# A change to a kernel

A Trainium2 kernel in raw Bass. Each change is traced through the code before it is run; then its result is given, and at the end why.

## The inputs

From the reference program:

~~~python
kernel_name = 'mk_xattn_ffn_d1_seqx_r4_236a9b'
_drawn_inputs = setup_inputs
def setup_inputs(seed: int=0):
    np.random.seed(seed)
    _w = jnp.asarray
    def _rec_inputs():
        import jax
        import jax.numpy as jnp
        _rk = jax.random.key(seed)
        x = -0.0002928 + 1 * jax.random.normal(jax.random.fold_in(_rk, 1), (2, 1024, 256), jnp.float32)
        _lenS = 1024 - jax.random.randint(jax.random.fold_in(_rk, 7), (2,), 0, max(1, 1024 // 4) + 1, jnp.int32)
        _lenS2 = 154 - jax.random.randint(jax.random.fold_in(_rk, 8), (2,), 0, max(1, 154 // 4) + 1, jnp.int32)
        _ctx_1024P = jax.random.normal(jax.random.fold_in(_rk, 11), (2, 16, 256), jnp.float32)
        _ctx_1024c = jax.random.dirichlet(jax.random.fold_in(_rk, 511), 0.3 * jnp.ones((16,), jnp.float32), (2, 154))
        _ctx_1024t = jnp.einsum('bsk,bkd->bsd', _ctx_1024c, _ctx_1024P)
        _ctx_1024t = _ctx_1024t * jax.lax.rsqrt(jnp.mean(jnp.square(_ctx_1024t)) + 1e-12) * 0.953939
        ctx_1024 = 0.000227908 + 0.99994 * (_ctx_1024t + 0.3 * jax.random.normal(jax.random.fold_in(_rk, 611), (2, 154, 256), jnp.float32))
        return (x, ctx_1024)
    x, ctx_1024 = _rec_inputs()
    def _L0_xattn_setup():
        import jax, jax.numpy as jnp
        import numpy as np
        HEADS = 16
        key = jax.random.key(seed)
        ks = jax.random.split(key, 6)
        b, n, m, dim = (2, 512, 128, 256)
        s = dim ** (-0.5)
        return {'x': jax.random.normal(ks[0], (b, n, dim), jnp.float32), 'mem': jax.random.normal(ks[1], (b, m, dim), jnp.float32), 'Wq': jax.random.normal(ks[2], (dim, dim), jnp.float32) * s, 'Wkv': jax.random.normal(ks[3], (dim, 2 * dim), jnp.float32) * s, 'Wout': jax.random.normal(ks[4], (dim, dim), jnp.float32) * s, 'bout': jnp.zeros((dim,), jnp.float32)}
    _L0_xattn_all = _L0_xattn_setup()
    _L0_xattn_in = {k: v for k, v in _L0_xattn_all.items() if k in ('Wq', 'Wkv', 'Wout', 'bout')}
    del _L0_xattn_all
    def _L0_ffn_setup():
        import jax, jax.numpy as jnp
        import numpy as np
        key = jax.random.key(seed)
        k0, k1, k2, k3 = jax.random.split(key, 4)
        B, S, D, F, E = (8, 512, 256, 512, 8)
        x = jax.random.normal(k0, (B, S, D), dtype=jnp.float32)
        Wg = jax.random.normal(k1, (D, E), dtype=jnp.float32) * 0.02
        W1 = jax.random.normal(k2, (E, D, F), dtype=jnp.float32) * 0.02
        W2 = jax.random.normal(k3, (E, F, D), dtype=jnp.float32) * 0.02
        return {'x': x, 'Wg': Wg, 'W1': W1, 'W2': W2}
    _L0_ffn_all = _L0_ffn_setup()
    _L0_ffn_in = {k: v for k, v in _L0_ffn_all.items() if k in ('Wg', 'W1', 'W2')}
    del _L0_ffn_all
    return {'x': x, 'ctx_1024': ctx_1024, 'L0_xattn_Wq': _L0_xattn_in['Wq'], 'L0_xattn_Wkv': _L0_xattn_in['Wkv'], 'L0_xattn_Wout': _L0_xattn_in['Wout'], 'L0_xattn_bout': _L0_xattn_in['bout'], 'L0_ffn_Wg': _L0_ffn_in['Wg'], 'L0_ffn_W1': _L0_ffn_in['W1'], 'L0_ffn_W2': _L0_ffn_in['W2']}
def setup_inputs(seed=0):
    import zlib
    import numpy as np
    out = dict(_drawn_inputs(seed))
    spreads = {'L0_xattn_bout': (0.0, 0.1)}
    factors = {'L0_ffn_Wg': 4.095, 'L0_ffn_W1': 3.907, 'L0_ffn_W2': 3.83}
    for name, (base, spread) in spreads.items():
        noise = np.random.default_rng([zlib.crc32(name.encode()), seed]).standard_normal(out[name].shape)
        drawn = base * np.exp(spread * noise) if base else spread * noise
        out[name] = jnp.asarray(drawn.astype(out[name].dtype))
    for name, factor in factors.items():
        out[name] = (out[name] * factor).astype(out[name].dtype)
    return out
~~~

## The kernel

This version passes the check below. Parts that the changes do not touch are left out, as marked.

~~~python
from contextlib import ExitStack
import concourse.bass as bass
from concourse import mybir
F32 = mybir.dt.float32
BF16 = mybir.dt.bfloat16
I32 = mybir.dt.int32
U32 = mybir.dt.uint32
U16 = mybir.dt.uint16
ALU = mybir.AluOpType
ACT = mybir.ActivationFunctionType
AX = mybir.AxisListType
P = 128
NB = 2
S = 1024
M = 154
D = 256
KT = D // P
H = 16
HD = D // H
NG = 4
GH = H // NG
J = M + S
JT = -(-J // P)
JP = JT * P
QT = S // P
T = NB * S
TT = T // P
E = 8
# ... lines 29 to 31 left out
NS = (T + E * (P - 1)) // P + 1
# ... lines 33 to 42 left out
XRING = 6
NST = 3
NS = -(-NS // RING) * RING
NS_MOST = (T // P + E // 2) // RING * RING
NOWHERE = 1 << 20
KROWS = NPROD * HD
SROWS = KROWS + 2
VC = 32
# ... lines 51 to 56 left out
STEPS = []
# ... lines 58 to 64 left out
NSTEP = len(STEPS)
# ... lines 66 to 80 left out
        c0 = c
# ... lines 82 to 87 left out
LAST = NB * NG - 1
def xattn_ffn(nc, x, ctx, Wq, Wkv, Wout, bout, Wg, W1, W2, out, rows_d, qd, kd, sums_d, recs_d, force_shift=False):
    es = ExitStack()
    with es:
        def sb(name, shape, dt=F32):
# ... lines 93 to 99 stand in the diff
        VN = NB * JT * D
# ... lines 101 to 107 stand in the diff
        c0 = GH * QT * 3
        mrow = piece_f[:, c0:c0 + GH * QT].rearrange("p (h q) -> p h q", h=GH)
        c0 += GH * QT
        shift = piece_f[:, c0:c0 + GH * QT].bitcast(BF16).rearrange("p (q h c) -> p q h c", q=QT, h=GH)
        c0 += GH * QT
        shiftT = piece_f[0:2 * GH, c0:c0 + S // 2].bitcast(BF16)
        mid = sb("mid", [P, NB * NG * S])
        xcT = mid[:, 0:NB * KT * JP].rearrange("p (b k n) -> p b k n", b=NB, k=KT)
        pk = mid[:, 0:NB * KT * S].rearrange("p (b k n) -> p b k n", b=NB, k=KT)
        raw = mid[:, NB * KT * S:NB * KT * S + S]
        den = mid[:, NB * KT * S + S:NB * KT * S + 2 * S]
        xn2a = mid[:, NB * KT * S + 2 * S:NB * KT * S + 2 * S + QT * D].rearrange("p (t n) -> p t n", t=QT)
        c0 = NB * KT * JP
        bias = mid[:, c0:c0 + D]
# ... lines 122 to 127 stand in the diff
        flat_t = sb("pbuf", [P, TT * XW])
        flat = flat_t[:, :]
        pbuf = flat[:, 0:2 * GH * S].rearrange("p (a h n) -> p a h n", a=2, h=GH)
        xn = flat[:, 0:TT * D].rearrange("p (t n) -> p t n", t=TT)
        xn2b = flat[:, 0:QT * D].rearrange("p (t n) -> p t n", t=QT)
        ctx_sb = flat[:, TT * D:TT * D + NB * 2 * D].rearrange("p (b t n) -> p b t n", b=NB, t=2)
        WK0 = TT * D
        c0 = WK0 + NB * 2 * D
        wq_sb = flat[:, c0:c0 + KT * D].rearrange("p (k n) -> p k n", k=KT)
        c0 += KT * D
# ... lines 138 to 144 stand in the diff
        tri = sb("tri", [P, P], BF16)
        heads = sb("heads", [P, P])
        same_e = sb("same_e", [P, P], BF16)
        prev_e = sb("prev_e", [P, P], BF16)
        before = sb("before", [P, P], BF16)
# ... lines 150 to 155 left out
        stats = sb("stats", [P, TT, 6])
        mv = sb("mv", [P, TT, 2])
        ve = sb("ve", [P, TT])
        rstd = sb("rstd", [P, TT])
# ... lines 160 to 168 left out
        ps = es.enter_context(nc.psum_tensor("ps", [P, 4096], F32))
        def bank(i):
            return ps[:, 512 * i:512 * i + 512]
# ... lines 172 to 186 left out
        w2_small = sem("w2_small")
# ... lines 188 to 193 left out
        dve_step = sem("dve_step")
# ... lines 195 to 198 left out
        tr_done = sem("tr_done")
        proj_ready = sem("proj_ready")
# ... lines 201 to 215 left out
        exp_done = sem("exp_done")
# ... lines 217 to 227 left out
        scaled = sem("scaled")
# ... lines 229 to 231 left out
        on_done = sem("on_done")
        back_ready = sem("back_ready")
        back_done = sem("back_done")
        wo_ready = sem("wo_ready")
        x1_done = sem("x1_done")
        xn2s_done = sem("xn2s_done")
# ... lines 238 to 247 stand in the diff
        pt_ready = sem("pt_ready")
# ... lines 249 to 278 left out
        def jobs_of(b):
            q = [[("q", b, m, n0, 512) for n0 in range(0, S, 512)] for m in range(KT)]
            k = [[("k", b, m, a, z - a) for (a, z) in ((0, M), (M, M + 512), (M + 512, J))] for m in range(KT)]
            v = [("v", b, t) for t in range(0, JT, 2)]
            flip = [[("t", b, q4, c) for c in range(KT)] for q4 in range(2)]
            if b == 0:
# ... lines 285 to 292 stand in the diff
            return bank((jn - len(JOBS)) % NBK)
        def flipped(b, end):
            return b * (1 + 2 * KT) + 1 + (KT * (min(end - M - 1, S - 1) // 512 + 1) if end > M else 0)
        QK = [n for n, j in enumerate(JOBS) if j[0] in "qk"]
        TR = [n for n, j in enumerate(JOBS) if j[0] in "tc"]
        VJ = [n for n, j in enumerate(JOBS) if j[0] == "v"]
        PER_HALF = 5
        PER_B = PER_HALF * KT
# ... lines 301 to 317 left out
        xT_sb = [work(D) for _ in range(2)]
# ... lines 319 to 333 stand in the diff
        route = [[v_st[i][:, :, :, :].rearrange("p t h c -> p (t h c)"), 0] for i in range(2)]
        route.append([flat[:, 2 * QT * D:2 * QT * D + JT * GH * VC], 0])
        def rwork(i, n):
            buf, at = route[i]
# ... lines 338 to 360 left out
        r_max = rwork(1, TT)
# ... lines 362 to 400 left out
        same_s = sb("same_s", [P, P], BF16)
# ... lines 402 to 408 stand in the diff
        def _(sp):
            xr = x.rearrange("b (t p) d -> p (b t) d", p=P)
            n = TT // 4
            for i in range(4):
                sp.dma_start(xres[:, i * n:(i + 1) * n, :], xr[:, i * n:(i + 1) * n, :]).then_inc(x_in[i], 16)
# ... lines 414 to 422 stand in the diff
                             ones_b[0:SROWS - KROWS, None, :].broadcast_to([SROWS - KROWS, GH * JP // P, P])).then_inc(ones_rows, 16)
                sp.dma_start(q_st[i][KROWS:SROWS, :, :].rearrange("p h n -> p (h n)").rearrange("p (a n) -> p a n", n=P),
                             zeros_b[0:SROWS - KROWS, None, :].broadcast_to([SROWS - KROWS, GH * S // P, P])).then_inc(ones_rows, 16)
            def store_pieces(i0, i1):
                for i in range(i0, i1):
                    kind, b, m, n0, w = JOBS[QK[i]]
# ... lines 429 to 473 left out
            def spread(g):
# ... lines 475 to 480 left out
                for r in range(GH):
                    at = GH * HD * pa + HD * r
# ... lines 483 to 486 left out
            for g in range(2 * NG - 1):
# ... lines 488 to 501 left out
                elif g == 4:
                    second_weights(range(0, E_EARLY))
            sp.wait_ge(v_in, 2 * NG)
            second_weights(range(E_EARLY, E))
            rd = rows_d.rearrange("(t p) n -> p t n", p=P)
# ... lines 507 to 517 stand in the diff
            fl = sp.value_load(more[0:1, 0:1], min_val=0, max_val=1)
# ... lines 519 to 521 left out
        @blk.gpsimd
# ... lines 523 to 528 stand in the diff
                                    base=0, pattern=[[-1, P]], channel_multiplier=1).then_inc(ident_made, 1)
# ... lines 530 to 571 left out
            def scale(g):
                b, k, at = g // NG, g % NG // 2, GH * HD * (g % 2)
                pool.wait_ge(v_in, min(g + 3, 2 * NG))
                pool.wait_ge(packed, 16 * GH * (g + 1))
                pool.wait_ge(den_in, 16 * GH * (g + 1))
                nc.gpsimd.tensor_tensor(pk[at:at + GH * HD, b, k, :], pk[at:at + GH * HD, b, k, :], den[at:at + GH * HD, :],
                                        ALU.mult).then_inc(scaled, 1)
                pool.wait_ge(scaled, g + 1)
            for g in range(2 * NG - 1):
                if g + 2 < 2 * NG:
                    pool.wait_ge(pv_done, (g + 1) * NSTEP + 2)
                    load_v(g % 2, (g + 2) // NG, (g + 2) % NG // 2)
# ... lines 584 to 590 stand in the diff
                                        bounds_check=T - 1, oob_is_err=False).then_inc(xs_in[k % XRING], 16)
# ... lines 592 to 612 left out
        def _(act):
# ... lines 614 to 619 left out
            act.dma_start(ctx_sb[0:M - P, :, 1, :], ctx[:, P:M, :].rearrange("b p d -> p b d")).then_inc(ctx_in, 16)
# ... lines 621 to 623 left out
            def square(i):
                w = JOBS[QK[i]][4]
                act.wait_ge(hi_done, i + 1)
                if i >= NSQ:
# ... lines 628 to 634 stand in the diff
                if job[0] == "t":
                    q4, k = job[2], job[3]
                    nc.scalar.copy(xcT[:, b, k, M + 512 * q4:M + 512 * q4 + 512], bk).then_inc(tr_done, 1)
# ... lines 638 to 643 stand in the diff
                    nc.scalar.copy(v_all[:, b, job[2]:job[2] + 2, :], bk.rearrange("p (t n) -> p t n", t=2)).then_inc(vcopy_done, 1)
                else:
                    w, sl = job[4], nqk % NPIECES
                    if nqk >= NPIECES:
                        act.wait_ge(qk_out[sl], 16 * (nqk // NPIECES))
                    nc.scalar.copy(piece[:, sl, 0, 0:w], bk[:, 0:w]).then_inc(hi_done, 1)
# ... lines 650 to 674 left out
            def take_raw(n, half):
# ... lines 676 to 679 left out
                else:
                    act.wait_ge(pv_done, 2 * NG * NSTEP + 2)
                nc.scalar.copy(raw[:, 512 * half:512 * half + 512], o_ps[:, 512 * half:512 * half + 512]).then_inc(last_raw, 1)
            def take_back(n, half):
                act.wait_ge(back_ready, n + 1)
                nc.scalar.copy(pk[GH * HD:P, 1, 1, 512 * half:512 * half + 512],
                               bank(BACK[half])[GH * HD:P, :]).then_inc(back_done, 1)
            def root2(n, t, w):
                act.wait_ge(ve2_done, n + 1)
                nc.scalar.activation(rstd[:, t:t + w], ve[:, t:t + w], ACT.Sqrt).then_inc(sqrt2_done, 1)
# ... lines 690 to 723 stand in the diff
            act.sem_inc(fg_done, 2)
# ... lines 725 to 729 left out
                                     accum_out=cnt_a[:, 0:1]).then_inc(acnt_done, 1)
# ... lines 731 to 736 stand in the diff
            nc.scalar.activation(warm[:, 4:5], ones_b[0:1, 0:1], ACT.Gelu)
# ... lines 738 to 741 left out
            def ffn_w(k):
                e = act.value_load(r_texp[0:1, k:k + 1], min_val=0, max_val=E - 1)
                act.wait_ge(fh_ready, k + 1)
                nc.scalar.copy(w1c_sb[k % 2], w1_sb[:, bass.ds(e * (KT * F), KT * F)]).then_inc(fw_done, 1)
# ... lines 746 to 753 left out
            def tiles(k0, k1):
# ... lines 755 to 767 left out
        def _(pe):
            pe.sem_inc(exp_done, NST)
# ... lines 770 to 772 left out
            def free_bank(jn):
                if jn in VJ:
                    pe.wait_ge(vcopy_done, VJ.index(jn) + 1)
                elif jn in TR:
# ... lines 777 to 782 stand in the diff
                pe.wait_ge(flag_done, b + 1)
                return pe.value_load(flag[0:1, b:b + 1], min_val=0, max_val=1)
            for jn, job in enumerate(JOBS):
                b, bk = job[1], job_bank(jn)
                if jn == len(JOBS) - 1:
# ... lines 788 to 790 left out
                if job[0] == "t":
                    q4, k = job[2], job[3]
                    for i in range(4):
                        pe.wait_ge(xn_done, b * QT + 4 * q4 + i + 1)
                        last = nc.tensor.transpose(bk[:, i * P:(i + 1) * P],
                                                   xn[:, b * QT + 4 * q4 + i, k * P:(k + 1) * P], ident[:, :])
                elif job[0] == "c":
                    pe.wait_ge(ident_made, 2)
                    pe.wait_ge(ctx_in, 32)
                    for k in range(KT):
                        nc.tensor.transpose(bk[:, k * M:k * M + P], ctx_sb[:, b, 0, k * P:(k + 1) * P], ident[:, :])
                        last = nc.tensor.transpose(bk[:, k * M + P:k * M + M],
                                                   ctx_sb[0:M - P, b, 1, k * P:(k + 1) * P], ident[0:M - P, 0:M - P])
                elif job[0] == "v":
                    t = job[2]
                    pe.wait_ge(w_in, 32)
                    pe.wait_ge(pad_done, 1)
                    pe.wait_ge(tr_done, flipped(b, (t + 2) * P))
                    for i in range(2):
# ... lines 810 to 815 stand in the diff
                    for m in range(KT):
                        for c in range(2):
                            at = (c * KT + m) * P
                            last = nc.tensor.matmul(bk[0:1, at:at + P], bpeak[:, b, m, c:c + 1], heads[:, :], start=True, stop=True)
                else:
# ... lines 821 to 823 left out
                    pe.wait_ge(tr_done, flipped(b, c0 + w))
                    for k in range(KT):
                        w_ap = (wq_sb if job[0] == "q" else wkv_sb)[:, k, m * P:(m + 1) * P]
                        last = nc.tensor.matmul(bk[:, 0:w], w_ap, xcT[:, b, k, c0:c0 + w],
# ... lines 828 to 833 left out
            def scores(pa, s, r, g0):
                pe.wait_ge(exp_done, (g0 * NSTEP + s) * GH + r + 1)
                for (t, q0, c0) in STEPS[s]:
                    for (a, z) in split_at_bank(c0, c0 + S - q0):
                        for c in range(0, P, 32):
                            last = nc.tensor.matmul(st_ps[(s * GH + r) % NST][c:c + 32, a:z],
                                                    k_st[pa][:, r, t * P + c:t * P + c + 32],
                                                    q_st[pa][:, r, q0 + a - c0:q0 + z - c0], start=True, stop=True,
                                                    skip_group_check=True)
# ... lines 843 to 863 left out
            def maxima(pa, g0):
# ... lines 865 to 881 left out
                for qt in range(QT):
                    last = nc.tensor.transpose(bt[:, qt * P:(qt + 1) * P],
# ... lines 884 to 891 left out
            def group(pa, g0, fl, before_g=None):
# ... lines 893 to 895 left out
                for s in range(NSTEP):
# ... lines 897 to 899 left out
                    scores(pa, s, NST, g0)
                    values_before(1, pa, s, g0, before_g)
            for g in range(2 * NG):
                if g == 2 * KT:
                    fl = shifted(1)
# ... lines 905 to 938 stand in the diff
                    at = (4 * half + i) * P
                    last = nc.tensor.transpose(bank(4 + half)[:, i * P:(i + 1) * P], raw[:, at:at + P], ident[:, :])
                last.then_inc(flip_ready, 1)
            def back(n, half):
                pe.wait_ge(on_done, n + 1)
# ... lines 944 to 989 stand in the diff
            pe.wait_ge(probs_done, 1)
            nc.tensor.transpose(bank(0)[:, 0:P], r_probs, ident[:, :]).then_inc(pt_ready, 1)
            for i in range(ROUNDS):
                at = bank(1 + i % 2)[:, 0:3]
                nc.tensor.matmul(at, ones_b[:, :], offset_b[:, 0:3], start=True, stop=False, skip_group_check=True)
# ... lines 995 to 997 left out
                nc.tensor.matmul(at[:, 2:3], same_h[:, :], cnt_a[:, 0:1], start=False, stop=True,
                                 skip_group_check=True).then_inc(tot_ready, 1)
            at = bank(5)[:, 0:1]
# ... lines 1001 to 1077 left out
        def _(v):
            steps = [0]
            def seq(ins):
                steps[0] += 1
                ins.then_inc(dve_step, 1)
                v.wait_ge(dve_step, steps[0])
# ... lines 1084 to 1102 left out
            def scale_rows(tiles, src, dst, done):
                for t in tiles:
                    nc.vector.tensor_scalar(dst(t), src(t), mv[:, t, 0:1], rstd[:, t:t + 1],
                                            ALU.subtract, ALU.mult).then_inc(done, 1)
# ... lines 1107 to 1173 left out
            def bound(b):
                v.wait_ge(norm_done, PER_B * (b + 1))
                for m in range(KT):
                    o = b * PER_B + m * PER_HALF
                    for c, (a, z) in enumerate([(o, o + 2), (o + 2, o + PER_HALF)]):
                        nc.vector.reduce_max(bpeak[:, b, m, c:c + 1], n2[:, a:z], AX.X).then_inc(bound_done, 1)
            def set_flag(b):
                jn = JOBS.index(("n", b))
                v.wait_ge(proj_ready, jn + 1)
                limit = (SAFE / SCALE) ** 2 if not force_shift else -1.0
                seq(nc.vector.tensor_copy(bsum, job_bank(jn)[0:1, 0:KT * P]))
# ... lines 1185 to 1190 stand in the diff
                elif i == 1:
                    means_of(2)
                    stats_of(3)
                elif i == 3:
# ... lines 1195 to 1204 left out
                elif i == 7:
                    head_constants()
                elif i == PER_B - 1:
                    bound(0)
                    expert_constants()
# ... lines 1210 to 1216 stand in the diff
                if i >= NREM:
                    v.wait_ge(low_done, i - NREM + 1)
                nc.vector.tensor_tensor(rem[:, i % NREM, 0:w], job_bank(QK[i])[:, 0:w],
                                        piece[:, i % NPIECES, 0, 0:w], ALU.subtract).then_inc(lo_done, 1)
                v.wait_ge(sq_done, i + 1)
                nc.vector.reduce_max(n2[:, n2_col(i):n2_col(i) + 1], sq[:, i % NSQ, 0:w], AX.X).then_inc(norm_done, 1)
# ... lines 1223 to 1225 left out
            def take_maxima(pa, g0):
# ... lines 1227 to 1240 left out
                nc.vector.tensor_tensor(shift[:, :, :, 1].rearrange("p q h -> p h q"), mrow[:, :, :], hi,
                                        ALU.subtract).then_inc(sh_done[pa], 1)
# ... lines 1243 to 1249 left out
            def masks(g0):
                for s in range(1, NSTEP):
                    if g0 == 0 and s == NSTEP - 2:
# ... lines 1253 to 1259 stand in the diff
                        for (t, q0, c0) in STEPS[s]:
                            w = min(P, S - q0)
                            off = 0
                            if t == 1:
                                w, off = 2 * P - M, M - P
                            a = pbuf[:, s % 2, r, c0:c0 + w]
                            last = nc.vector.scalar_tensor_tensor(a, a, 3.0e38, seen[:, off:off + w], ALU.min, ALU.mult)
                        last.then_inc(mask_done, 1)
            def take_outputs(g0):
                v.wait_ge(biased, TT)
                v.wait_ge(pv_done, g0 * NSTEP + NSTEP + 2)
# ... lines 1271 to 1282 left out
            for g in range(2 * NG):
# ... lines 1284 to 1299 stand in the diff
                    nc.vector.bn_aggr(mv[:, t, :], stats[:, t, :]).then_inc(dve_step, 1)
                    steps[0] += 1
                v.wait_ge(dve_step, steps[0])
                nc.vector.tensor_scalar_add(ve[:, t0:t0 + w], mv[:, t0:t0 + w, 1], EPS).then_inc(ve2_done, 1)
            def refine2(n, t0, n_t, shifted):
                a, w = rstd[:, t0:t0 + n_t], nt1[:, t0:t0 + n_t]
                v.wait_ge(sqrt2_done, n + 1)
                seq(nc.vector.reciprocal(a, a))
                seq(nc.vector.tensor_tensor(w, a, a, ALU.mult))
                seq(nc.vector.tensor_tensor(w, w, ve[:, t0:t0 + n_t], ALU.mult))
                seq(nc.vector.tensor_scalar(w, w, -0.5, 1.5, ALU.mult, ALU.add))
                seq(nc.vector.tensor_tensor(a, a, w, ALU.mult))
                if shifted:
                    nc.vector.scalar_tensor_tensor(shift2[:, t0:t0 + n_t], mv[:, t0:t0 + n_t, 0], -1.0, a,
                                                   ALU.mult, ALU.mult).then_inc(refined, 1)
            def divide(n, half):
                v.wait_ge(flip_ready, n + 1)
                src = bank(4 + half).rearrange("p (g c) -> p g c", c=VC)
# ... lines 1318 to 1345 stand in the diff
            seq(nc.vector.memset(r_one, 1.0))
# ... lines 1347 to 1349 left out
            seq(nc.vector.memset(r_ind[:, 0:TT], 0.0))
# ... lines 1351 to 1361 stand in the diff
            nc.vector.scalar_tensor_tensor(pr, pr, 0.5, r_max[:, :, None].broadcast_to([P, TT, E]),
                                           ALU.mult, ALU.mult).then_inc(probs_done, 1)
# ... lines 1364 to 1369 left out
            for half, shifts in enumerate(SHIFTS):
# ... lines 1371 to 1374 left out
                for n, w in enumerate(STEPS_OF[half]):
                    for j in range(1, 3):
                        last = nc.vector.tensor_scalar(r_junk[j], r_key[half], c[:, j:j + 1], 0.0, ALU.is_ge, ALU.add,
# ... lines 1378 to 1512 left out
~~~

## The check

Each version is built for the chip and then run in the instruction-level simulator with its race detector on. The run must end, and the outputs must be finite and agree with the reference within bounds. A version can fail by a data race, a semaphore race, a deadlock, NaN or inf, wrong values, a read of memory that it has not written, or a refusal by the build. The simulator fills memory that was never written with NaN and refuses most reads of bytes that still belong to an earlier tile.

## Change 1, to the kernel above

~~~diff
--- before.py
+++ after.py
@@ -93,7 +93,9 @@
             return es.enter_context(nc.sbuf_tensor(name, shape, dt))
         def sem(name):
             return es.enter_context(nc.semaphore(name))
-        xres = sb("xres", [P, TT, D])
+        xe = sb("xe", [P, TT, D + E])
+        xres = xe[:, :, 0:D]
+        lx = xe[:, :, D:]
         wts = sb("wts", [P, E * KT * F + E * FT * D])
         w1_sb = wts[:, 0:E * KT * F]
         w2_sb = wts[:, E * KT * F:]
@@ -101,7 +103,7 @@
         v_all = wts[:, E * KT * F + E * FT * D - VN:].rearrange("p (b t n) -> p b t n", b=NB, t=JT)
         E_EARLY = (E * FT * D - VN) // (FT * D)
         piece = w1_sb[:, 0:NPIECES * 3 * 512 // 2].bitcast(BF16).rearrange("p (a c n) -> p a c n", a=NPIECES, c=3)
-        piece_f = sb("piece_f", [P, 2304])
+        piece_f = sb("piece_f", [P, 2048])
         sq = piece_f[:, 0:NSQ * 256].bitcast(BF16).rearrange("p (a n) -> p a n", a=NSQ)
         bsum = piece_f[0:1, NSQ * 256:NSQ * 256 + KT * P]
         mx = piece_f[:, 0:GH * QT * 3].rearrange("p (h q j) -> p h q j", h=GH, q=QT)
@@ -122,6 +124,19 @@
         c0 += D
         icol = mid[:, c0:c0 + P].bitcast(I32)
         ic2 = mid[:, c0 + P:c0 + 2 * P].bitcast(I32)
+        c0 += 2 * P
+        mean_f = mid[:, c0:c0 + P]
+        c0 += P
+        woT = mid[:, c0:c0 + KT * D].rearrange("p (k n) -> p k n", k=KT)
+        c0 += KT * D
+        lxT = mid[:, c0:c0 + S // 2]
+        c0 += S // 2
+        wgc = mid[:, c0:c0 + KT * 32].rearrange("p (k e) -> p k e", k=KT)
+        c0 += KT * 32
+        bout_c = mid[:, c0:c0 + KT]
+        c0 += KT
+        bw = mid[:, c0:c0 + E]
+        std1 = mid[:, c0 + E:c0 + E + TT]
         q_st = [sb(f"q_st{i}", [SROWS, GH, S], BF16) for i in range(2)]
         k_st = [sb(f"k_st{i}", [SROWS, GH, JP], BF16) for i in range(2)]
         v_st = [sb(f"v_st{i}", [P, JT, GH, VC]) for i in range(2)]
@@ -138,7 +153,7 @@
         wkv_sb = flat[:, c0:c0 + KT * 2 * D].rearrange("p (k n) -> p k n", k=KT)
         c0 += KT * 2 * D
         rem = flat[:, c0:c0 + NREM * 512].rearrange("p (a n) -> p a n", a=NREM)
-        wout_sb = sb("wout_sb", [P, KT, D])
+        wout_sb = sb("wout_sb", [P, KT, D + E])
         wg_sb = sb("wg_sb", [P, KT, E])
         ident = sb("ident", [P, P])
         ident_b = sb("ident_b", [P, P], BF16)
@@ -238,10 +253,12 @@
         refined = sem("refined")
         ve2_done = sem("ve2_done")
         sqrt2_done = sem("sqrt2_done")
-        xn2_done = sem("xn2_done")
-        xt2_ready = sem("xt2_ready")
-        xt2_done = sem("xt2_done")
-        lg_ready = sem("lg_ready")
+        mean_made = sem("mean_made")
+        wgc_done = sem("wgc_done")
+        woT_done = sem("woT_done")
+        extra_done = sem("extra_done")
+        lxT_done = sem("lxT_done")
+        lx_done = sem("lx_done")
         lsub_done = sem("lsub_done")
         lexp_done = sem("lexp_done")
         probs_done = sem("probs_done")
@@ -285,8 +302,8 @@
                 return ([("c", b), k[0][0]] + flip[0] + [q[0][0], v[0], k[0][1], v[1]] + flip[1]
                         + [q[0][1], k[0][2], q[1][0], k[1][0], v[2], k[1][1], v[3], q[1][1], v[4], k[1][2]])
             return ([("c", b), k[0][0], k[1][0]] + flip[0] + [q[0][0], k[0][1]] + flip[1]
-                    + [("n", 0), q[0][1], v[0], k[0][2], q[1][0], q[1][1], k[1][1], k[1][2], v[1], v[2], v[3], v[4],
-                       ("n", 1)])
+                    + [("n", 0), q[0][1], ("s", b), ("w", b), v[0], k[0][2], ("l", b), q[1][0], ("g", b), q[1][1], ("m", b),
+                       k[1][1], k[1][2], v[1], v[2], v[3], v[4], ("n", 1)])
         JOBS = jobs_of(0) + jobs_of(1)
         NBK = 8
         def job_bank(jn):
@@ -319,15 +336,11 @@
         hT_sb = [work(F) for _ in range(2)]
         y_sb = [work(D) for _ in range(RING)]
         xs_sb = [work(XW) for _ in range(XRING)]
-        WTILES = [0, 2, 4, 6, 12, 14, 8, 10]
-        WBANK = [0, 1, 2, 3, 5, 2, 4, 3]
-        BACK = [1, 6]
-        FLIPPED = [0, 6, 5, 2, 0, 6, 4, 3]
-        NXT = 3
+        WTILES = list(range(QT)) + [12, 13, 14, 15, 8, 9, 10, 11]
+        WBANK = [0, 1, 2, 3, 1, 7, 2, 3] + [1, 7, 2, 3] * 2
+        BACK = [0, 6]
         HC = GH * HD
         on_sb = piece_f[:, 0:2 * 5 * HC].rearrange("p (a c) -> p a c", a=2)
-        c0 = 2 * 5 * HC
-        xt2_sb = piece_f[:, c0:c0 + NXT * 2 * D].rearrange("p (a n) -> p a n", a=NXT)
         w2c_sb = [flat[:, FT * D * (4 + i):FT * D * (5 + i)] for i in range(2)]
         w1c_sb = [piece_f[:, i * KT * F:(i + 1) * KT * F] for i in range(2)]
         TE = TT * E
@@ -402,7 +415,7 @@
         prev_s = heads[:, 0:P // 2].bitcast(BF16)
         unbefore = heads[:, P // 2:P].bitcast(BF16)
         warm = sb("warm", [1, 5])
-        c0 = 2 * 5 * HC + NXT * 2 * D
+        c0 = 2 * 5 * HC
         rec = piece_f[:, c0:c0 + 2 * 4 * GH].rearrange("p (a g) -> p a g", a=2)
         blk = es.enter_context(nc.Block())
         @blk.sync
@@ -414,9 +427,10 @@
                 if i == 1:
                     sp.dma_start(wq_sb[:, :, :], Wq.rearrange("(k p) n -> p k n", p=P)).then_inc(w_in, 16)
                     sp.dma_start(wkv_sb[:, :, :], Wkv.rearrange("(k p) n -> p k n", p=P)).then_inc(w_in, 16)
-            sp.dma_start(wout_sb[:, :, :], Wout.rearrange("(k p) n -> p k n", p=P)).then_inc(w2_small, 16)
+            sp.dma_start(wout_sb[:, :, 0:D], Wout.rearrange("(k p) n -> p k n", p=P)).then_inc(w2_small, 16)
             sp.dma_start(wg_sb[:, :, :], Wg.rearrange("(k p) n -> p k n", p=P)).then_inc(w2_small, 16)
             sp.dma_start(bias[:, :], bout.partition_broadcast(P)).then_inc(bias_in, 16)
+            sp.dma_start(bout_c, bout.rearrange("(k p) -> p k", p=P), allow_slow_non_contiguous=True).then_inc(w2_small, 16)
             sp.wait_ge(ones_made, 2)
             for i in range(2):
                 sp.dma_start(k_st[i][KROWS:SROWS, :, :].rearrange("p h n -> p (h n)").rearrange("p (a n) -> p a n", n=P),
@@ -507,11 +521,9 @@
             def rows_away(c, src):
                 sp.dma_start(rd[:, 4 * c:4 * c + 4, 0:D], src).then_inc(rows_sent, 16)
                 sp.dma_start(rd[:, 4 * c:4 * c + 4, D:2 * D], xres[:, 4 * c:4 * c + 4, :]).then_inc(rows_sent, 16)
-            for n, c in enumerate((0, 1, 3)):
+            for n, c in enumerate((0, 1, 3, 2)):
                 sp.wait_ge(xn2s_done, 4 * n + 4)
                 rows_away(c, (xn2a if c < 2 else xn2b)[:, 4 * (c % 2):4 * (c % 2) + 4, :])
-            sp.wait_ge(xn2_done, 4)
-            rows_away(2, xn2b[:, 0:4, :])
             for u in range(RING):
                 sp.wait_ge(sent[u], 16 * (NS_MOST // RING))
             sp.wait_ge(texp_done, 2)
@@ -523,6 +535,8 @@
         def _(pool):
             nc.gpsimd.memset(ones_b[:, :], 1.0).then_inc(ones_made, 1)
             nc.gpsimd.memset(zeros_b[:, :], 0.0).then_inc(ones_made, 1)
+            nc.gpsimd.memset(mean_f, -1.0 / D).then_inc(mean_made, 1)
+            nc.gpsimd.memset(wgc, 0.0).then_inc(mean_made, 1)
             nc.gpsimd.memset(ident[:, :], 0.0).then_inc(ident_made, 1)
             pool.wait_ge(ident_made, 1)
             nc.gpsimd.affine_select(out=ident[:, :], in_=ident[:, :], compare_op=ALU.not_equal, fill=1.0,
@@ -584,7 +598,6 @@
                 scale(g)
             pool.wait_ge(idx_done, 1)
             pool.wait_ge(rows_sent, 16 * 2 * (TT // 4))
-            pool.wait_ge(lg_ready, TT)
             def take(k):
                 pool.sem_inc(index_there, 1)
                 pool.indirect_dma_start(xs_sb[k % XRING], None, rows_d[:, :], bass.IndirectOffsetOnAxis(slot_tok[:, k:k + 1], 0),
@@ -628,7 +641,7 @@
                     act.wait_ge(norm_done, i - NSQ + 1)
                 nc.scalar.activation(sq[:, i % NSQ, 0:w], piece[:, i % NPIECES, 0, 0:w], ACT.Square).then_inc(sq_done, 1)
             for jn, job in enumerate(JOBS):
-                if job[0] == "n":
+                if job[0] in "nsgm":
                     continue
                 act.wait_ge(proj_ready, jn + 1)
                 bk, b = job_bank(jn), job[1]
@@ -638,6 +651,10 @@
                     nt += 1
                     if nt == KT:
                         root(1)
+                elif job[0] == "w":
+                    nc.scalar.copy(woT, bk.rearrange("p (k n) -> p k n", k=KT)).then_inc(woT_done, 1)
+                elif job[0] == "l":
+                    nc.scalar.copy(lxT, bk).then_inc(lxT_done, 1)
                 elif job[0] == "c":
                     nc.scalar.copy(xcT[:, b, :, 0:M], bk[:, 0:KT * M].rearrange("p (k n) -> p k n", k=KT)).then_inc(tr_done, 1)
                 elif job[0] == "v":
@@ -690,34 +707,22 @@
             def normal(t):
                 nc.scalar.activation((xn2a if t < QT else xn2b)[:, t % QT, :], xres[:, t, :], ACT.Identity,
                                      bias=shift2[:, t:t + 1], scale=rstd[:, t:t + 1]).then_inc(xn2s_done, 1)
-            def take_xt2(n):
-                act.wait_ge(xt2_ready, n + 1)
-                if n >= NXT:
-                    act.wait_ge(lg_ready, 2 * (n - NXT + 1))
-                nc.scalar.copy(xt2_sb[:, n % NXT, :], bank(FLIPPED[n])).then_inc(xt2_done, 1)
             take_raw(0, 1)
             take_raw(1, 0)
             take_back(0, 1)
             take_back(1, 0)
             root2(0, 0, QT)
             act.wait_ge(refined, 1)
-            for t in range(0, 4):
+            for t in range(0, QT):
                 normal(t)
-            take_xt2(0)
-            for t in range(4, 6):
-                normal(t)
-            take_xt2(1)
-            for t in range(6, 8):
-                normal(t)
-            take_xt2(2)
-            take_xt2(3)
-            root2(1, QT, QT)
+            root2(1, 12, 4)
             act.wait_ge(refined, 2)
             for t in range(12, 16):
                 normal(t)
-            for n in range(4, 8):
-                take_xt2(n)
+            root2(2, 8, 4)
             nc.scalar.activation(warm[:, 2:3], ones_b[0:1, 0:1], ACT.Exp)
+            act.wait_ge(refined, 3)
+            normal(8)
             act.wait_ge(lsub_done, 1)
             nc.scalar.activation(r_probs, r_probs, ACT.Exp).then_inc(lexp_done, 1)
             act.sem_inc(fx_done, 2)
@@ -731,6 +736,8 @@
             with nc.allow_low_precision(reason="counts of at most 128"):
                 for i in range(ROUNDS):
                     compare(i)
+                    if i < 3:
+                        normal(9 + i)
                 act.wait_ge(cand_made, ROUNDS + 1)
                 nc.scalar.activation(r_side, r_key[1], ACT.Sign, scale=-1.0, bias=cand[:, 0:1],
                                      accum_out=lt_n[:, 0:1]).then_inc(acnt_done, 1)
@@ -777,6 +784,16 @@
                     pe.wait_ge(tr_done, TR.index(jn) + 1)
                 elif jn in QK:
                     pe.wait_ge(lo_done, QK.index(jn) + 1)
+                elif JOBS[jn][0] == "s":
+                    pe.wait_ge(wgc_done, 1)
+                elif JOBS[jn][0] == "w":
+                    pe.wait_ge(woT_done, 1)
+                elif JOBS[jn][0] == "g":
+                    pe.wait_ge(extra_done, 2)
+                elif JOBS[jn][0] == "l":
+                    pe.wait_ge(lxT_done, 1)
+                elif JOBS[jn][0] == "m":
+                    pe.wait_ge(lx_done, 1)
                 else:
                     pe.wait_ge(flag_done, JOBS[jn][1] + 1)
             def shifted(b):
@@ -810,6 +827,37 @@
                         for k in range(KT):
                             last = nc.tensor.matmul(bk[:, i * D:(i + 1) * D], xcT[:, b, k, (t + i) * P:(t + i + 1) * P],
                                                     wkv_sb[:, k, D:2 * D], start=(k == 0), stop=(k == KT - 1))
+                elif job[0] == "s":
+                    pe.wait_ge(w2_small, 48)
+                    pe.wait_ge(mean_made, 2)
+                    for k in range(KT):
+                        last = nc.tensor.matmul(bk[:, 0:E], mean_f, wg_sb[:, k, :], start=(k == 0), stop=(k == KT - 1))
+                elif job[0] == "w":
+                    for k in range(KT):
+                        for i in range(KT):
+                            last = nc.tensor.transpose(bk[:, k * D + i * P:k * D + (i + 1) * P], wout_sb[:, i, k * P:(k + 1) * P],
+                                                       ident[:, :])
+                elif job[0] == "l":
+                    pe.wait_ge(wgc_done, 1)
+                    pe.wait_ge(tr_done, len(TR))
+                    for k in range(KT):
+                        for c in range(4):
+                            a = M + S // 2 * (c % 2)
+                            last = nc.tensor.matmul(bk[32 * c:32 * c + 32, :], wgc[:, k, :], xcT[:, c // 2, k, a:a + S // 2],
+                                                    start=(k == 0), stop=(k == KT - 1), skip_group_check=True)
+                elif job[0] == "g":
+                    pe.wait_ge(woT_done, 1)
+                    for i in range(KT):
+                        for k in range(KT):
+                            last = nc.tensor.matmul(bk[:, i * E:(i + 1) * E], woT[:, k, i * P:(i + 1) * P], wgc[:, k, 0:E],
+                                                    start=(k == 0), stop=(k == KT - 1))
+                    for k in range(KT):
+                        last = nc.tensor.matmul(bk[:, KT * E:(KT + 1) * E], bout_c[:, k:k + 1].broadcast_to([P, P]), wgc[:, k, 0:E],
+                                                start=(k == 0), stop=(k == KT - 1))
+                elif job[0] == "m":
+                    pe.wait_ge(lxT_done, 1)
+                    for i in range(4):
+                        last = nc.tensor.transpose(bk[:, i * P:(i + 1) * P], lxT[:, i * P:(i + 1) * P], ident[:, :])
                 elif job[0] == "n":
                     pe.wait_ge(heads_made, 1)
                     pe.wait_ge(bound_done, 2 * KT * (b + 1))
@@ -905,34 +953,18 @@
                 group(g % 2, g, fl, g - 1 if g else None)
             def wout(n):
                 t, b = WTILES[n], WTILES[n] // QT
-                for i in range(2):
-                    at = (t % QT + i) * P
-                    for k in range(KT):
-                        last = nc.tensor.matmul(bank(WBANK[n])[:, i * D:(i + 1) * D], pk[:, b, k, at:at + P], wout_sb[:, k, :],
-                                                start=(k == 0), stop=(k == KT - 1))
+                at = t % QT * P
+                for k in range(KT):
+                    last = nc.tensor.matmul(bank(WBANK[n])[:, 0:D + E], pk[:, b, k, at:at + P], wout_sb[:, k, :],
+                                            start=(k == 0), stop=(k == KT - 1))
                 last.then_inc(wo_ready, 1)
             pe.wait_ge(exp_done, 2 * NG * NSTEP * GH + NST - 2)
             pe.wait_ge(scaled, NG)
-            pe.wait_ge(w2_small, 32)
+            pe.wait_ge(extra_done, 2)
             wout(0)
             wout(1)
             for half in range(2):
                 values(1, NSTEP - 1, 2 * NG - 1, half)
-            def xt2(n, tiles):
-                for i, t in enumerate(tiles):
-                    src = (xn2a if t < QT else xn2b)[:, t % QT, :]
-                    for k in range(KT):
-                        last = nc.tensor.transpose(bank(FLIPPED[n])[:, (i * KT + k) * P:(i * KT + k + 1) * P],
-                                                   src[:, k * P:(k + 1) * P], ident[:, :])
-                last.then_inc(xt2_ready, 1)
-            def logits(n, tiles):
-                pe.wait_ge(xt2_done, n + 1)
-                for i, t in enumerate(tiles):
-                    for k in range(KT):
-                        last = nc.tensor.matmul(bank(7)[:, t * E:(t + 1) * E],
-                                                xt2_sb[:, n % NXT, (i * KT + k) * P:(i * KT + k + 1) * P], wg_sb[:, k, :],
-                                                start=(k == 0), stop=(k == KT - 1))
-                    last.then_inc(lg_ready, 1)
             def flip(n, half):
                 pe.wait_ge(last_raw, n + 1)
                 for i in range(4):
@@ -944,46 +976,27 @@
                 for i in range(4):
                     last = nc.tensor.transpose(bank(BACK[half])[:, i * P:(i + 1) * P], on_sb[:, half, i * HC:(i + 2) * HC], ident[:, :])
                 last.then_inc(back_ready, 1)
-            pe.wait_ge(exp_done, 2 * NG * NSTEP * GH + NST - 1)
+            pe.wait_ge(exp_done, 2 * NG * NSTEP * GH + NST)
             wout(2)
             wout(3)
-            pe.wait_ge(exp_done, 2 * NG * NSTEP * GH + NST)
             flip(0, 1)
             flip(1, 0)
+            pe.wait_ge(x1_done, 2)
+            wout(4)
+            wout(5)
             back(0, 1)
-            pe.wait_ge(x1_done, 2)
             back(1, 0)
-            pe.wait_ge(scaled, 2 * NG - 1)
-            pe.wait_ge(back_done, 1)
-            wout(4)
             pe.wait_ge(x1_done, 3)
-            wout(5)
-            pe.wait_ge(back_done, 2)
             wout(6)
             pe.wait_ge(x1_done, 4)
             wout(7)
-            order = [(0, 1), (2, 3), (4, 5), (6, 7), (8, 9), (12, 13), (10, 11), (14, 15)]
-            for n, tiles in enumerate(order):
-                if tiles[0] < QT:
-                    pe.wait_ge(xn2s_done, tiles[1] + 1)
-                elif tiles[0] >= 12:
-                    pe.wait_ge(xn2s_done, QT + tiles[1] - 11)
-                else:
-                    pe.wait_ge(xn2_done, tiles[1] - 7)
-                if n == 2:
-                    pe.wait_ge(x1_done, 5)
-                elif n == 3:
-                    pe.wait_ge(x1_done, 6)
-                elif n == 6:
-                    pe.wait_ge(x1_done, 7)
-                elif n == 7:
-                    pe.wait_ge(x1_done, 8)
-                elif n >= 4:
-                    pe.wait_ge(xt2_done, n - 3)
-                xt2(n, tiles)
-                if n >= 1:
-                    logits(n - 1, order[n - 1])
-            logits(7, order[7])
+            pe.wait_ge(scaled, 2 * NG - 1)
+            pe.wait_ge(back_done, 1)
+            for n in range(8, TT):
+                pe.wait_ge(x1_done, n - 3)
+                if n == 12:
+                    pe.wait_ge(back_done, 2)
+                wout(n)
             def keep_running(n):
                 for _ in range(n):
                     nc.tensor.matmul(bank(4)[:, 0:P], ones_b[:, :], same_e[:, :], start=True, stop=True)
@@ -1185,6 +1198,29 @@
                 seq(nc.vector.tensor_tensor(bsum, bsum, job_bank(jn)[0:1, KT * P:2 * KT * P], ALU.mult))
                 seq(nc.vector.reduce_max(bnd[0:1, 0:1], bsum, AX.X))
                 nc.vector.tensor_scalar(flag[0:1, b:b + 1], bnd[0:1, 0:1], limit, None, ALU.is_gt).then_inc(flag_done, 1)
+            def centre_gates():
+                jn = JOBS.index(("s", 1))
+                v.wait_ge(proj_ready, jn + 1)
+                v.wait_ge(mean_made, 2)
+                nc.vector.tensor_tensor(wgc[:, :, 0:E], wg_sb[:, :, :], job_bank(jn)[:, None, 0:E].broadcast_to([P, KT, E]),
+                                        ALU.add).then_inc(wgc_done, 1)
+            def fold_gates():
+                jn = JOBS.index(("g", 1))
+                v.wait_ge(proj_ready, jn + 1)
+                nc.vector.tensor_copy(wout_sb[:, :, D:], job_bank(jn)[:, 0:KT * E].rearrange("p (k e) -> p k e", k=KT)).then_inc(extra_done, 1)
+                nc.vector.tensor_copy(bw, job_bank(jn)[:, KT * E:(KT + 1) * E]).then_inc(extra_done, 1)
+                seq(nc.vector.tensor_tensor(std1, ve[:, :], rstd[:, :], ALU.mult))
+            def first_logits():
+                jn = JOBS.index(("m", 1))
+                v.wait_ge(proj_ready, jn + 1)
+                v.wait_ge(extra_done, 2)
+                for c in range(4):
+                    nc.vector.tensor_tensor(lx[:, 4 * c:4 * c + 4, :],
+                                            job_bank(jn).rearrange("p (i c e) -> p i c e", i=4, c=4)[:, :, c, 0:E],
+                                            std1[:, 4 * c:4 * c + 4, None].broadcast_to([P, 4, E]), ALU.mult).then_inc(dve_step, 1)
+                    steps[0] += 1
+                v.wait_ge(dve_step, steps[0])
+                nc.vector.tensor_tensor(lx, lx, bw[:, None, :].broadcast_to([P, TT, E]), ALU.add).then_inc(lx_done, 1)
             def between(i):
                 if i == 0:
                     stats_of(2)
@@ -1210,7 +1246,12 @@
                 elif i == PER_B + 3:
                     set_flag(0)
                 elif i == PER_B + 4:
+                    centre_gates()
                     order_constants()
+                elif i == PER_B + 6:
+                    fold_gates()
+                elif i == PER_B + 7:
+                    first_logits()
             for i in range(len(QK)):
                 kind, b, m, n0, w = JOBS[QK[i]]
                 v.wait_ge(hi_done, i + 1)
@@ -1253,7 +1294,7 @@
                         digit_constants()
                     if g0 == 1 and s == NSTEP - 1:
                         count_constants()
-                    if g0 > 0 and s == NSTEP - 2:
+                    if g0 > 0 and s == NSTEP - (3 if g0 == LAST else 2):
                         reciprocals(g0 - 1)
                     for r in range(GH):
                         v.wait_ge(exp_done, (g0 * NSTEP + s) * GH + r + 1 + NST)
@@ -1284,16 +1325,14 @@
                 if g % (2 * KT) == 0:
                     fl = v.value_load(flag[0:1, g // (2 * KT):g // (2 * KT) + 1], min_val=0, max_val=1)
                 group(g % 2, g, fl, g - 1 if g else None)
-            def x1_pair(n):
+            def x1_row(n):
                 t = WTILES[n]
                 v.wait_ge(wo_ready, n + 1)
-                x2 = xres[:, t:t + 2, :].rearrange("p t n -> p (t n)")
-                nc.vector.tensor_tensor(x2, x2, bank(WBANK[n]), ALU.add).then_inc(x1_done, 1)
+                nc.vector.tensor_tensor(xe[:, t, :], xe[:, t, :], bank(WBANK[n])[:, 0:D + E], ALU.add).then_inc(x1_done, 1)
             def stats2(n):
                 v.wait_ge(x1_done, n + 1)
-                for u in (WTILES[n], WTILES[n] + 1):
-                    nc.vector.bn_stats(stats[:, u, :], xres[:, u, :]).then_inc(dve_step, 1)
-                    steps[0] += 1
+                nc.vector.bn_stats(stats[:, WTILES[n], :], xres[:, WTILES[n], :]).then_inc(dve_step, 1)
+                steps[0] += 1
             def means2(t0, w):
                 v.wait_ge(dve_step, steps[0])
                 for t in range(t0, t0 + w):
@@ -1318,28 +1357,41 @@
                 seq(nc.vector.reciprocal(rec[:, half, :], src[:, :, HD]))
                 nc.vector.tensor_tensor(on_sb[:, half, HC:].rearrange("p (g d) -> p g d", d=HD), src[:, :, 0:HD],
                                         rec[:, half, :, None].broadcast_to([P, 4 * GH, HD]), ALU.mult).then_inc(on_done, 1)
-            x1_pair(0)
-            x1_pair(1)
+            x1_row(0)
+            x1_row(1)
             seq(nc.vector.memset(on_sb[:, :, 0:HC], 0.0))
             stats2(0)
+            stats2(1)
+            x1_row(2)
+            x1_row(3)
             divide(0, 1)
             divide(1, 0)
-            x1_pair(2)
-            x1_pair(3)
-            stats2(1)
             stats2(2)
             stats2(3)
+            x1_row(4)
+            x1_row(5)
+            stats2(4)
+            stats2(5)
+            x1_row(6)
+            stats2(6)
+            x1_row(7)
+            stats2(7)
             means2(0, QT)
-            x1_pair(4)
-            x1_pair(5)
+            x1_row(8)
             refine2(0, 0, QT, True)
-            x1_pair(6)
-            x1_pair(7)
-            for n in range(4, 8):
-                stats2(n)
-            means2(QT, QT)
-            refine2(1, QT, QT, True)
-            scale_rows(range(8, 12), lambda t: xres[:, t, :], lambda t: xn2b[:, t - QT, :], xn2_done)
+            x1_row(9)
+            stats2(8)
+            x1_row(10)
+            stats2(9)
+            x1_row(11)
+            stats2(10)
+            stats2(11)
+            means2(12, 4)
+            x1_row(12)
+            refine2(1, 12, 4, True)
+            x1_row(13)
+            stats2(12)
+            stats2(13)
             seq(nc.vector.tensor_tensor(lower_e, before[:, :], prev_e[:, :], ALU.subtract))
             seq(nc.vector.tensor_scalar(lower_e, lower_e, 1.0 / TT, None, ALU.mult))
             seq(nc.vector.tensor_scalar(ident_2, ident_b[:, :], 2.0, None, ALU.mult))
@@ -1351,11 +1403,16 @@
             seq(nc.vector.tensor_scalar(fcol_n, fcol[:, :], -1.0, None, ALU.mult))
             seq(nc.vector.tensor_scalar(r_mark, fcol[:, 0:NS], float(P), TO_TILES, ALU.mult, ALU.add))
             seq(nc.vector.tensor_scalar(r_tilev, fcol[:, 0:TT], float(P), float(T), ALU.mult, ALU.subtract))
-            v.wait_ge(lg_ready, TT)
-            lg = bank(7)[:, 0:TE].rearrange("p (t e) -> p t e", e=E)
+            x1_row(14)
+            stats2(14)
+            x1_row(15)
+            stats2(15)
+            means2(8, 4)
+            refine2(2, 8, 4, True)
             pr = r_probs.rearrange("p (e t) -> p t e", e=E)
-            seq(nc.vector.reduce_max(r_max, lg, AX.X))
-            nc.vector.tensor_tensor(pr, lg, r_max[:, :, None].broadcast_to([P, TT, E]), ALU.subtract).then_inc(lsub_done, 1)
+            seq(nc.vector.tensor_tensor(pr, lx, rstd[:, :, None].broadcast_to([P, TT, E]), ALU.mult))
+            seq(nc.vector.reduce_max(r_max, pr, AX.X))
+            nc.vector.tensor_tensor(pr, pr, r_max[:, :, None].broadcast_to([P, TT, E]), ALU.subtract).then_inc(lsub_done, 1)
             v.wait_ge(lexp_done, 1)
             seq(nc.vector.reduce_sum(r_max, pr, AX.X))
             seq(nc.vector.reciprocal(r_max, r_max))
~~~

### Trace

1. The diff in order.
 - `xres` becomes columns 0:256 of `xe` [P,16,264]; `lx` is columns 256:264.
 - `piece_f` shrinks from 2304 to 2048.
 - `mid` gains `mean_f`, `woT`, `lxT`, `wgc`, `bout_c`, `bw`, `std1`. `wout_sb` widens to 264.
 - Semaphores `xn2_done`, `xt2_*` and `lg_ready` go; six arrive.
 - Batch 1 gains jobs s, w, l, g, m.
 - `WTILES`, `WBANK` and `BACK` are rewritten; `xt2_sb` goes and `rec` moves to 640.
 - SP loads `bout_c` and sends chunks (0,1,3,2). Pool does two memsets and loses the `lg_ready` wait.
 - ACT copies w and l, and normalises all rows.
 - PE runs the new jobs, one-tile `wout`, and no transposes of xn2.
 - V gets three gate helpers, an earlier `reciprocals` in the last group, `x1_row`, and logits from `lx`.

2. Space. `xe` adds 16·8·4 = 512 B, `wout_sb` adds 64 B, `piece_f` gives back 1024 B, so the total falls. Among the visible users of `piece_f`: `w1c_sb` ends at 2·1024 = 2048; `mx`, `mrow`, `shift`, `shiftT` end at 96+32+32+512 = 672; `on_sb` ends at 640 and `rec` at 640+32 = 672. `bsum` ends at NSQ·256+256, and NSQ is left out; it fits for NSQ up to 7. This one stays unseen.

3. Layout of `mid`. JP = 1280, so `xcT` ends at 5120. `bias` 5120–5376, `icol`/`ic2` to 5632, `mean_f` to 5760, `woT` to 6272, `lxT` to 6784, `wgc` to 6848, `bout_c` to 6850, `bw` to 6858, `std1` to 6874. Over these lie `den` (5120–6144) and `xn2a` (6144–8192). Can `den` land on `woT` too early? It is filled from outputs of a group, and PE runs every job before any group. `xn2a` is written only by `normal`, after `refined`. Both close.

4. First writes. `mean_made` gets two increments on Pool and every wait asks for 2. `w2_small` now has three DMAs, and job s waits 48, the full count. V reads `wg_sb` in `centre_gates` after `proj_ready` for s, so the load is covered. PE's w follows s in order. l and g rest on `wgc_done` and `woT_done`. `bw` is read after `extra_done` 2, `std1` after `seq`.

5. The arithmetic. s gives -mean(Wg) on every partition, so `wgc` is Wg centred over D. `woT[c,k,r]` = Wout[r, 128k+c], so g gives Wout·wgc, and its third block bout·wgc from a zero-step stationary operand. `std1` = ve·rstd = sqrt(ve), hence std1·(xn·wgc) = x·wgc. After x1 the row holds x1·wgc, and times the second rstd it is the logit. That matches the removed path.

6. Job l's PSUM. For k=0, c=0..3 start in partitions 0, 32, 64, 96; k=1 accumulates. The Trainium skill's PSUM page clears written bits per bank and quadrant, so the four open groups do not disturb each other. In g each group finishes before the next starts, and clearing bits leaves data. m's transposes put token tile i at columns 128i and chunk c at 32c, so `lx[:, 4*c+i]` takes batch c//2, half c%2: tile 4c+i. Right.

7. Banks of the jobs. Let n0 be a: q01 a+1, s a+2, w a+3, v0 a+4, k02 a+5, l a+6, q10 a+7, g a+8, q11 a+9, m a+10, k11, k12, v1–v4, n1 a+17. m (a+10) frees s through `wgc_done`, k11 frees w, v2 frees l, v4 frees g through `extra_done` 2. m itself is eighth from last, so no `free_bank` inside the job loop covers it. Could a group write bank 0 while V reads it? n1 waits `bound_done` 8, which needs norm_done 20, hence V past i=19; `first_logits` at i=17 waited on `dve_step` after its four bank reads. Ordered.

8. Cycle there? V at 14 waits s, which PE issues right after q01. PE's l waits `wgc_done` from that point. V at 16 waits g, which waits ACT's copy of w, made before v0. V at 17 waits m, which waits ACT's `lxT` copy. g's bank needs flag 1, set at i=13. No loop.

9. V itself never waits for `lx_done`, while `x1_row` reads `lx` on V. Is that read-after-write open? The Trainium skill's VectorE page says the DRAIN alone does not make such a read safe. Here later V instructions, `bound_done` of batch 1 among them, are waited by PE in n1, whose wo_ready V then waits; VectorE is a strict FIFO, so that increment covers the earlier write of `lx`, whatever the hundreds of instructions between. It closes on that order.

10. Tail banks. wout 0,1 use banks 0,1 after the same exp_done threshold as before; 2,3 wait one step more. flips use 5 and 4. wout 4 takes bank 1 after x1_done 2; wout 5 takes bank 7 after both `last_raw`. `back(0,1)` uses 6, also after both raws; `back(1,0)` uses 0, read by x1_row(0). wout 6 and 7 wait x1_done 3 and 4 for banks 2 and 3. n=8 waits 5 for bank 1 (n=4), n=9 waits 6 for bank 7 (n=5), n=12 waits 9 for n=8, n=15 waits 12 for n=11. All exact.

11. Values in `pk`. n=8..11 are tiles 12–15, half 1, under `back_done` 1; n=12..15 are tiles 8–11, under `back_done` 2. `scaled` 7 covers groups 4–6.

12. Tail cycle. V: x1 0–3, divides need flips, which PE issues after wout 3. wout 4,5 precede the backs; wout 6,7 follow. V's x1_row(8) before refine2(0) needs `back_done` 1; ACT's take_backs precede root2(0). x1_row(12) before refine2(1) needs x1_done 9 and `back_done` 2, both earlier. Finishes. refine2 counts 1,2,3 match root2 n=0,1,2, and stats for tiles 12–15 are n=8..11.

13. Removed waits. SP: xn2s_done 4, 8, 12, 16 match tiles 0–3, 4–7, 12–15, 8–11; rows 9–11 come in `compare` rounds 0–2, so ROUNDS must be at least 3; its value is left out. Pool's `rows_sent` 128 follows all of x1 and the normalising, and the PE reads that `lg_ready` guarded are gone. The router's work buffers over `v_st` and `flat` are written after x1_row(13), long after PE's last `values`. bank 0 for the probabilities follows `probs_done`; bank 4 follows on_done 2.

14. `reciprocals(6)` now at s = NSTEP-3 of the last group. STEPS and the place of `take_outputs` are left out; with ten key tiles NSTEP looks near 6, so s = 3 occurs. Whether `take_outputs(6)` precedes it is not visible.

15. Weighing. Every printed access closes. The riskiest new access is m's bank 0 against group 0, closed by `pe.wait_ge(bound_done, 2 * KT * (b + 1))`. What remains is hidden constants: NSQ against 2048 (a build refusal) and the earlier `reciprocals` (a deadlock). Neither is shown to fail, so the forecast is a pass.

Verdict before the run: it passes the check (chance of passing: 77 in 100).

### Result

The version passed the check. It also gave the right result on a Trainium2 chip.

## Why change 1 passed

A near version failed with a data race:

~~~text
PsumBankConflict: PSUM bank conflict (core 0): PE WRITE(ps) and the earlier DVE READ(ps) both use PSUM bank 1, partitions 0-31, and nothing orders them: the earlier instruction is DVE instruction #492 and engine PE is only synchronized with DVE instructions through #489.
Prior Instruction I-9814 : DVE TensorTensor wait:S[wo_ready]>=5 out=[dt.float32@xe_set+1056:[[4224, 128], [1, 264]]] in=[dt.float32@xe_set+1056:[[4224, 128], [1, 264]], dt.float32@ps_set+512:[[4096, 128], [1, 264]]] op=AluOpType.add  update:S[x1_done]++1
[cut]
~~~

From that version to this one:

~~~diff
--- before.py
+++ after.py
@@ -339,5 +339,5 @@
         WTILES = list(range(QT)) + [12, 13, 14, 15, 8, 9, 10, 11]
         WBANK = [0, 1, 2, 3, 1, 7, 2, 3] + [1, 7, 2, 3] * 2
-        BACK = [1, 6]
+        BACK = [0, 6]
         HC = GH * HD
         on_sb = piece_f[:, 0:2 * 5 * HC].rearrange("p (a c) -> p a c", a=2)
~~~

The tightest place is `back(1, 0)`, which PE issues right after `wout(4)`, `wout(5)` and `back(0, 1)`. Its only wait inside is `on_done` 2, and the last `x1_done` wait before it is 2. `WBANK[4]` is 1, so bank 1 then holds a result that `x1_row(4)` still has to read.

With `BACK = [0, 6]` the transposes go to bank 0, last read by `x1_row(0)`, which `pe.wait_ge(x1_done, 2)` covers. Bank 1 is next written by `wout(8)`, after `x1_done` 5.

The near version had `BACK = [1, 6]`. The message names the read: `wo_ready` >= 5, `ps_set+512`, 264 columns, which is `x1_row(4)` on bank 1. DVE order after the second divide is `stats2(2)`, `stats2(3)`, `x1_row(4)`. Instruction #489 plus three is #492, so the synchronised point is likely `divide(1, 0)`. The PE write is likely `back(1, 0)`; the message does not name it.

The kernel before the change also had `BACK = [1, 6]`, but there `WBANK[4]` was 5, so bank 1's last reader was `x1_pair(1)`, covered by the same wait for 2.

The deciding rule is in the Trainium skill's PSUM page: two engines on one bank and quadrant at once collide, so bank use must be semaphore-guarded. The checker enforces it.

The trace in hindsight. The forecast was right. Step 10 decided it: "`back(1,0)` uses 0, read by x1_row(0)", with bank 1 reused by n=8 only under `x1_done` 5. It did not spell out that `x1_done` 2 is what frees bank 0. Step 15 ranked m's bank 0 as the riskiest access, while the near version failed at the `BACK` choice.

Steps 2, 13 and 14 rested on left-out values: NSQ, ROUNDS, STEPS and the place of `take_outputs`. Step 9's "hundreds of instructions" was an estimate. The pass settles that these raise no fault in the checked run, and the run on the chip gave the right result.

To carry over. When a table of PSUM banks is rewritten, recheck every other writer of those banks: for each write, find the last reader of the bank in the new order and the wait count that covers that reader, even where the writer's own bank number did not change.
